# Transformer decoder block: gated mixer, ReLU-feature cross-attention, top-2 mixture of experts

A Trainium2 kernel in raw Bass, and a series of changes to it. Each change is traced through the code, then its result is given.

The kernel runs a decoder block over four batches of 512 positions. A first loop over the batches normalises, mixes through a gated convolution over `v_hist`, and builds the key-value products `kvw_hi` and `kvw_lo`. After it `project` gives the folded query weights that replace `feat_hi` and `feat_lo`, and `attention` takes sixteen heads per batch while the expert weights are split into high and low parts. Tokens are then routed to two experts each, multiplied block by block, and added back. Each engine has its own instruction stream, ordered by counting semaphores; SBUF of the closed stack `first` is reused by the expert weights and by `second`.

## The inputs

The reference program's inputs, by name, type and shape:

~~~text
x: float32 [4, 512, 128]
ctx_1024: float32 [4, 77, 128]
L0_attn_Wu: float32 [256, 128]
L0_attn_bu: float32 [256]
L0_attn_Wv: float32 [256, 128]
L0_attn_bv: float32 [256]
L0_attn_Wo: float32 [128, 256]
L0_attn_bo: float32 [128]
L0_attn_zero: float32 [8, 1]
L0_attn_pos: float32 [8, 255]
L0_xattn_Wq: float32 [128, 16, 64]
L0_xattn_Wk: float32 [128, 16, 64]
L0_xattn_Wv: float32 [128, 16, 64]
L0_xattn_Wo: float32 [16, 64, 128]
L0_xattn_proj: float32 [128, 64]
L0_ffn_router_w: float32 [8, 128]
L0_ffn_w_gate: float32 [8, 256, 128]
L0_ffn_w_up: float32 [8, 256, 128]
L0_ffn_w_down: float32 [8, 128, 256]
~~~

## The kernel

This version passes the check below. Parts that the changes do not touch are left out, as marked.

~~~python
import concourse.bass as bass
from concourse import mybir
from contextlib import ExitStack
F32 = mybir.dt.float32
F32R = mybir.dt.float32r
BF16 = mybir.dt.bfloat16
I32 = mybir.dt.int32
U32 = mybir.dt.uint32
ALU = mybir.AluOpType
ACT = mybir.ActivationFunctionType
AX = mybir.AxisListType
P = 128
NB = 4
POS = 512
TPB = POS // P
TILES = NB * TPB
D1 = 256
MH, MHD = 8, 32
CTX = 77
H, DH, M = 16, 64, 128
HA = P + 2
G = 4
NG = H // G
UNITS = H // 2
LAG = 3
E, HID = 8, 256
TOKENS = NB * POS
TOPK = 2
CAP = TOKENS
ROW = P + 2
PAD_ROW = E * CAP
BLOCKS = 40
RING = 8
EBITS = 3
LN_EPS = 1e-5
RMS_EPS = 1e-8
RELU_EPS = 1e-3
RATIO = float(M) ** -0.5
NO_DEST = TOPK * TOKENS
def decoder_kernel(nc, x, ctxT, wuv, bu, bv, woaT, bo, coef, wkv, wqo, projT, router, wgu, wd,
                   out, xs, ys):
    with ExitStack() as ctx:
        def sb(name, shape, dt=F32, stack=ctx):
            return stack.enter_context(nc.sbuf_tensor(name, shape, dt))
        def sem(name):
            return ctx.enter_context(nc.semaphore(name))
        X = sb("X", [P, TILES, P])
        y2T_hi = sb("y2T_hi", [P, NB, POS], F32R)
        y2T_lo = sb("y2T_lo", [P, NB, POS], F32R)
        feat_hi = sb("feat_hi", [P, H * M], F32R)
        feat_lo = sb("feat_lo", [P, H * M], F32R)
        kvw_hi = sb("kvw_hi", [P, NB, H * HA], F32R)
        kvw_lo = sb("kvw_lo", [P, NB, H * HA], F32R)
        router_sb = sb("router_sb", [P, E])
        outT = sb("outT", [P, POS])
        y2 = sb("y2", [P, TPB, P])
        ident = sb("ident", [P, P])
        stats = sb("stats", [P, TILES, 6])
        moments = sb("moments", [P, TILES, 2])
        moments_b = sb("moments_b", [P, TPB, 2])
        rstd = sb("rstd", [P, TPB])
        var_eps = sb("var_eps", [P, TPB])
        p_mhalf = sb("p_mhalf", [P, TILES])
        iota_e = sb("iota_e", [P, E])
        tri = sb("tri", [P, E, E])
        before = sb("before", [P, P], BF16)
        ones_bf = sb("ones_bf", [P, P], BF16)
        dest = sb("dest", [P, NB, TOPK, TPB], I32)
        seq = sb("seq", [1, BLOCKS])
        pad_row = sb("pad_row", [P, ROW])
        base = sb("base", [P, E])
        table = sb("table", [1, BLOCKS], I32)
        word_of = sb("word_of", [1, BLOCKS // RING], I32)
        shifts = sb("shifts", [1, BLOCKS // RING, RING])
        with ExitStack() as first:
            def sa(name, shape, dt=F32):
                return sb(name, shape, dt, first)
            projT_sb = sa("projT_sb", [DH, M])
            wkv_sb = sa("wkv_sb", [P, H, P])
            wqo_sb = sa("wqo_sb", [P, H, P])
            wvo_hi = sa("wvo_hi", [P, H * P], F32R)
            wvo_lo = sa("wvo_lo", [P, H * P], F32R)
            ctxT_sb = sa("ctxT_sb", [P, NB * CTX])
            ctxT_hi = sa("ctxT_hi", [P, NB * CTX], F32R)
            ctxT_lo = sa("ctxT_lo", [P, NB * CTX], F32R)
            kp = sa("kp", [CTX, 2, G * M])
            vw = sa("vw", [CTX, 2, G, HA])
            wuv_hi = sa("wuv_hi", [P, 2 * D1], F32R)
            wuv_lo = sa("wuv_lo", [P, 2 * D1], F32R)
            woa_sb = sa("woa_sb", [P, 2, P])
            woa_hi = sa("woa_hi", [P, 2, P], F32R)
            woa_lo = sa("woa_lo", [P, 2, P], F32R)
            bias_v = sa("bias_v", [P, 2])
            bias_u = sa("bias_u", [P, 2])
            bias_o = sa("bias_o", [P, 1])
            coef_sb = sa("coef_sb", [P, 2, NB])
            xn = sa("xn", [P, TPB, P])
            xnT_hi = sa("xnT_hi", [P, POS], F32R)
            xnT_lo = sa("xnT_lo", [P, POS], F32R)
            v_hist = sa("v_hist", [P, NB, 2, POS])
            u_sb = sa("u_sb", [P, 2, POS])
            acc = sa("acc", [P, 2, 2, POS])
            wuv_sb = acc[:, 1, 0, :]
            o_hi = sa("o_hi", [P, 2, POS], F32R)
            o_lo = sa("o_lo", [P, 2, POS], F32R)
            ln1 = sa("ln1", [P, 9, TILES])
            p_half = sa("p_half", [P, TILES])
            p_mone = sa("p_mone", [P, TILES])
        V_EPS, RSTD, STD, RMS, INV, SCALE, ONE_RSTD, NEG_SHIFT, SHIFT = range(9)
        wgu_hi = sb("wgu_hi", [P, E, 2 * HID], F32R)
        wgu_lo = sb("wgu_lo", [P, E, 2 * HID], F32R)
        wd_hi = sb("wd_hi", [P, E, HID], F32R)
        wd_lo = sb("wd_lo", [P, E, HID], F32R)
        with ExitStack() as second:
            def sc(name, shape, dt=F32):
                return sb(name, shape, dt, second)
            relu_z = sc("relu_z", [P, 2, POS])
            q = sc("q", [P, 2, POS])
            q_hi = sc("q_hi", [P, 4, POS], F32R)
            q_lo = sc("q_lo", [P, 4, POS], F32R)
            rden = sc("rden", [P, 2, TPB])
            wgu_raw = sc("wgu_raw", [P, 2, 2 * HID])
            wd_raw = sc("wd_raw", [P, 2, HID])
            rows = sc("rows", [P, TOPK, TPB, ROW])
            y3T = sc("y3T", [P, POS])
            l_max = sc("l_max", [P, TPB])
            l_sub = sc("l_sub", [P, TPB, E])
            l_exp = sc("l_exp", [P, TPB, E])
            l_sum = sc("l_sum", [P, TPB])
            prob = sc("prob", [P, TPB, E])
            top_v = sc("top_v", [P, TPB, 8])
            top_i = sc("top_i", [P, TPB, 8], U32)
            top_f = sc("top_f", [P, TPB, TOPK])
            chosen = sc("chosen", [P, TPB, TOPK, E])
            taken = sc("taken", [P, TPB, E], BF16)
# ... lines 136 to 160 left out
        bank = [ctx.enter_context(nc.psum_tensor(f"bank{i}", [P, POS], F32)) for i in range(2)]
        num = ctx.enter_context(nc.psum_tensor("num", [P, TPB, POS], F32))
        bank += [num[:, i, :] for i in range(4)]
        bank += [ctx.enter_context(nc.psum_tensor(f"bank{i}", [P, POS], F32)) for i in (6, 7)]
# ... lines 165 to 215 left out
        def t_job(kind, n):
            order = [("xn", 0)]
            for m in range(1, NB):
                order += [("xn", m), ("out", m - 1), ("y2", m - 1)]
            order += [("out", NB - 1), ("y2", NB - 1)]
            return order.index((kind, n))
        def split_matmul(ps, a_hi, a_lo, b_hi, b_lo, start=True, stop=True):
            nc.tensor.matmul(ps, a_hi, b_hi, start=start, stop=False)
            nc.tensor.matmul(ps, a_hi, b_lo, start=False, stop=False)
            return nc.tensor.matmul(ps, a_lo, b_hi, start=False, stop=stop)
        def batch(t, n):
            return t[:, n, :] if isinstance(n, int) else t[:, bass.ds(n, 1), :].rearrange("p a c -> p (a c)")
        def tile_of(n, t):
            return X[:, TPB * n + t, :] if isinstance(n, int) else \
                X[:, bass.ds(n * TPB + t, 1), :].rearrange("p a c -> p (a c)")
        xs_blocks = xs.rearrange("(a p) c -> p a c", p=P)
        x_view = x.rearrange("n (t p) d -> n p t d", p=P)
        out_view = out.rearrange("n (t p) d -> n p t d", p=P)
        ys_view = ys.rearrange("(k n t p) d -> k n p t d", k=TOPK, n=NB, p=P)
        FILL_ROWS = xs_blocks.shape[1]
        CONSTS = 16 + RING
        PE_OUT, PE_Y2, ACT_Y2, DVE_Y2, POOL_LN2 = 1, 5, 5, 2, 2
        POOL_NORM = 3
        SCATTER = (13, 13, 14, 15)
        LATE_LO = (13, 14, 15)
        EARLY_LO = H - len(LATE_LO)
        DVE_NORM = 1
        DVE_ROUTE = (3, 4, 5, 5, 6, 6, 7, 7, 9, 9)
        ACT_Y3 = 6
        ACT_EXP = 8
        PE_Y3, PE_LOGITS, PE_RANKS = 6, 7, 12
        ROUTE_STEPS = 24
        TAKEN_STEP = 16
        FILLS = 3 * 16
        TABLE_STEPS = 17
        LN1_STEPS = 10
        tx_bank, gu_bank, th_bank, dn_bank = bank[6:8], bank[0:2], bank[2:4], bank[4:6]
        def wait_past(eng, semaphore, value):
            if not isinstance(value, int) or value > 0:
                eng.wait_ge(semaphore, value)
        def wait_lo(eng, n, h):
            if h < 0:
                n, h = n - 1, h + H
            if isinstance(n, int) and n < 0:
                return
            if h in LATE_LO:
                eng.wait_ge(q_lo_late, n * len(LATE_LO) + LATE_LO.index(h) + 1)
            else:
                eng.wait_ge(q_lo_done, n * EARLY_LO + h + 1)
        def over_batches(eng, body, end):
            body(0, None)
            with eng.Fori(1, NB) as n:
                body(n, n - 1)
            end()
        def wait_alone(eng, semaphore, value):
            eng.wait_ge(semaphore, value)
            if not isinstance(value, int):
                eng.sem_inc(waits_passed, 1)
# ... lines 274 to 294 left out
        def _(sp):
# ... lines 296 to 299 left out
            sp.dma_start(wqo_sb[:, :, :], wqo).then_inc(ld_wqo, 16)
            sp.dma_start(wuv_sb, wuv).then_inc(ld_wuv, 16)
            for dst, src in ((bias_v[:, :], bv), (bias_u[:, :], bu), (bias_o[:, :], bo), (coef_sb[:, :, :], coef)):
                sp.dma_start(dst, src).then_inc(ld_small, 16)
# ... lines 304 to 306 left out
            for a in range(0, FILL_ROWS, 43):
                sp.dma_start(xs_blocks[:, a:a + 43, :],
                             pad_row[:, :].unsqueeze(1).broadcast_to([P, 43, ROW])).then_inc(filled, 16)
            sp.wait_ge(wq_lo_done, NG)
            sp.wait_ge(o_full, NB)
            sp.wait_ge(ks_free, UNITS * NB)
            for e in range(E):
                if e >= 2:
                    sp.wait_ge(moe_split, 2 * (e - 1))
                sp.dma_start(wgu_raw[:, e % 2, :], wgu[:, e, :]).then_inc(ld_moe[e % 2], 16)
                sp.dma_start(wd_raw[:, e % 2, :], wd[:, e, :]).then_inc(ld_moe[e % 2], 16)
            sp.wait_ge(table_step, TABLE_STEPS - 3)
            sp.wait_ge(sent, 16 * TOPK * TPB * NB)
# ... lines 320 to 341 left out
        def _(pool):
            g = nc.gpsimd
            made = []
            def const(ins):
                ins.then_inc(consts, 1)
                made.append(ins)
# ... lines 348 to 396 left out
            def split(dst_hi, dst_lo, src, done, count):
                g.tensor_copy(dst_hi, src).then_inc(done, 1)
                pool.wait_ge(done, count + 1)
                g.tensor_tensor(dst_lo, src, dst_hi, ALU.subtract).then_inc(done, 1)
            pool.wait_ge(ld_woa, 16)
            split(woa_hi[:, :, :], woa_lo[:, :, :], woa_sb[:, :, :], woa_split, 0)
            def ln_rstd(var_ap, step_sem, count):
                g.tensor_scalar(var_eps[:, :], var_ap, LN_EPS, None, ALU.add).then_inc(step_sem, 1)
                pool.wait_ge(step_sem, count + 1)
                g.tensor_tensor(rstd[:, :], var_eps[:, :], p_mhalf[:, 0:TPB], ALU.pow).then_inc(step_sem, 1)
            def ln2(n):
                pool.wait_ge(ln2_moments, TPB * (n + 1))
                ln_rstd(moments_b[:, :, 1], ln2_step, 2 * n)
            for n in range(NB):
# ... lines 411 to 417 left out
                if n + 1 < NB:
                    pool.wait_ge(t_full, t_job("xn", n) + 1)
                    for t in range(TPB * (n + 1), TPB * (n + 2)):
                        g.tensor_scalar(xn[:, t % TPB, :], X[:, t, :], moments[:, t, 0:1], ln1[:, SCALE, t:t + 1],
                                        ALU.subtract, ALU.mult).then_inc(xn_done, 1)
                if n:
                    ln2(n - 1)
                pool.wait_ge(o_hi_done, n + 1)
                g.tensor_tensor(o_lo[:, :, :], acc[:, n % 2, :, :], o_hi[:, :, :], ALU.subtract).then_inc(o_lo_done, 1)
            pool.wait_ge(filled, FILLS)
            def third_norm(m):
                wait_alone(pool, ln3_moments, m * TPB + TPB)
                g.tensor_scalar(var_eps[:, :], moments_b[:, :, 1], LN_EPS, None, ALU.add).then_inc(ln3_step, 1)
                if not isinstance(m, int) or m > 0:
                    wait_alone(pool, sent, m * 16 * TOPK * TPB)
                pool.wait_ge(ln3_step, m * 2 + 1)
                g.tensor_tensor(rstd[:, :], var_eps[:, :], p_mhalf[:, 0:TPB], ALU.pow).then_inc(ln3_step, 1)
                g.tensor_copy(rows[:, :, :, P].bitcast(I32),
                              batch4(dest, m).rearrange("p a k t -> p (a k) t")).then_inc(dest_done, 1)
            def batch4(t, m):
                return t[:, m:m + 1, :, :] if isinstance(m, int) else t[:, bass.ds(m, 1), :, :]
# ... lines 439 to 448 left out
            def attention(n, m):
                for k in range(H):
                    if m is None and k == POOL_LN2:
                        ln2(NB - 1)
                    if m is not None and k == POOL_NORM:
                        third_norm(m)
                    for t in range(TPB):
                        if m is not None and k == SCATTER[t]:
                            scatter(m, t)
                    if k not in LATE_LO:
                        f = n * H + k
                        pool.wait_ge(q_hi_done, f + 1)
                        wait_past(pool, num_done, (f - 3) * TPB)
                        g.tensor_tensor(q_lo[:, k % 4, :], q[:, k % 2, :], q_hi[:, k % 4, :], ALU.subtract).then_inc(q_lo_done, 1)
                    if m is None and k % 2 == 0:
                        e = k // 2
                        pool.wait_ge(moe_hi_done, 2 * e + 2)
                        g.tensor_tensor(wgu_lo[:, e, :], wgu_raw[:, e % 2, :], wgu_hi[:, e, :], ALU.subtract).then_inc(moe_split, 1)
                        g.tensor_tensor(wd_lo[:, e, :], wd_raw[:, e % 2, :], wd_hi[:, e, :], ALU.subtract).then_inc(moe_split, 1)
            def last_routing():
                third_norm(NB - 1)
                for t in range(TPB):
                    scatter(NB - 1, t)
                pool.wait_ge(sent, NB * 16 * TOPK * TPB)
                pool.sem_inc(waits_passed, 1)
            over_batches(pool, attention, last_routing)
            def take_meta(s, j, turn):
                wait_alone(pool, ld_xb[j], turn * 16 + 16)
# ... lines 477 to 486 left out
        def _(act):
# ... lines 488 to 490 left out
            a.preload_act_table(ACT.Silu)
            def copy(dst, src, **kw):
                return a.activation(dst, src, ACT.Copy, **kw)
            for g in range(NG):
                act.wait_ge(wk_full, g + 1)
                copy(feat_hi[:, POS * g:POS * (g + 1)], fold_bank[g], scale=RATIO).then_inc(wk_hi_done, 1)
            act.wait_ge(ld_ctx, 16)
            copy(ctxT_hi[:, :], ctxT_sb[:, :]).then_inc(ctx_hi_done, 1)
            for g in range(NG):
                act.wait_ge(wvo_full, g + 1)
                copy(wvo_hi[:, POS * g:POS * (g + 1)], fold_bank[g]).then_inc(wvo_hi_done, 1)
            act.wait_ge(ld_wuv, 16)
            copy(wuv_hi[:, :], wuv_sb).then_inc(wuv_hi_done, 1)
            act.wait_ge(ld_small, 16 * 5)
            act.wait_ge(consts, CONSTS)
            def y2T_high(n):
                act.wait_ge(t_full, t_job("y2", n) + 1)
                copy(y2T_hi[:, n, :], t_bank).then_inc(y2T_hi_done, 1)
            def mixer_output(n):
                act.wait_ge(o_full, n + 1)
                if n:
                    act.wait_ge(t_full, t_job("out", n - 1) + 1)
                a.activation(outT[:, :], o_bank, ACT.Identity, bias=bias_o[:, 0:1]).then_inc(outT_done, 1)
            for n in range(NB):
                def values(i):
                    f = NG * n + i
                    act.wait_ge(vw_full, f + 1)
                    if f >= 2:
                        act.wait_ge(ks_full, 2 * (f - 1))
                    copy(vw[:, i % 2, :, 0:P], kv_bank[1][0:CTX, :].rearrange("p (h d) -> p h d", h=G)).then_inc(vw_done, 1)
                def kvw_high(u):
                    act.wait_ge(ks_full, UNITS * n + u + 1)
                    copy(kvw_hi[:, n, 2 * HA * u:2 * HA * (u + 1)], ks_bank[u % 2][:, 0:2 * HA]).then_inc(ks_hi_done, 1)
                values(0)
                act.wait_ge(t_full, t_job("xn", n) + 1)
                if n:
                    act.wait_ge(uv_full, 4 * n)
                copy(xnT_hi[:, :], t_bank).then_inc(xnT_hi_done, 1)
                values(1)
                for i in range(4):
# ... lines 531 to 533 left out
                    dst, bias = (v_hist[:, n, i, :], bias_v) if i < 2 else (u_sb[:, i - 2, :], bias_u)
                    a.activation(dst, uv_bank[i % 2], ACT.Silu, bias=bias[:, i % 2:i % 2 + 1]).then_inc(uv_evac, 1)
                    if n and i == 0:
                        mixer_output(n - 1)
                kvw_high(0)
                kvw_high(1)
                values(2)
                kvw_high(2)
                kvw_high(3)
                values(3)
                kvw_high(4)
                kvw_high(5)
                kvw_high(6)
                kvw_high(7)
                if n:
                    y2T_high(n - 1)
                act.wait_ge(o_prod, n + 1)
                if n:
                    act.wait_ge(o_full, n)
                copy(o_hi[:, :, :], acc[:, n % 2, :, :]).then_inc(o_hi_done, 1)
            for g in range(NG):
                if g == 2:
                    mixer_output(NB - 1)
                act.wait_ge(wq_full, g + 1)
                copy(feat_hi[:, POS * g:POS * (g + 1)], uv_bank[g % 2],
                     scale=RATIO).then_inc(wq_hi_done, 1)
            a.preload_act_table(ACT.Exp)
            act.wait_ge(ks_free, UNITS * NB)
            act.wait_ge(wq_lo_done, NG)
            def q_high(f, slot):
                act.wait_ge(q_done, f + 1)
                wait_past(act, num_done, (f - 3) * TPB)
                copy(q_hi[:, slot % 4, :], q[:, slot % 2, :]).then_inc(q_hi_done, 1)
            def turned_rows(m):
                act.wait_ge(tb_full, m + 1)
                copy(y3T[:, :], t_bank).then_inc(y3T_done, 1)
            def second_rows(m):
                act.wait_ge(y3_done, m * TPB + TPB)
                copy(rows[:, 1, :, 0:P], rows[:, 0, :, 0:P]).then_inc(y3_twice, 1)
            def exponentials(m):
                act.wait_ge(route, m * ROUTE_STEPS + 3)
                a.activation(l_exp[:, :, :], l_sub[:, :, :], ACT.Exp).then_inc(exp_done, 1)
            def attention(n, m):
                for k in range(H):
                    f = n * H + k
                    act.wait_ge(z_full, f + 1)
                    wait_past(act, q_done, f - 1)
                    a.activation(relu_z[:, k % 2, :], z_bank[k % 2], ACT.Relu).then_inc(relu_done, 1)
                    if k or m is not None:
                        q_high(f - 1, (k - 1) % H)
                    wait_lo(act, n, k - 2)
                    act.wait_ge(relu_done, f + 1)
                    copy(q[:, k % 2, :], relu_z[:, k % 2, :], bias=RELU_EPS).then_inc(q_done, 1)
                    if m is None and k % 2 == 0:
                        e = k // 2
                        act.wait_ge(ld_moe[e % 2], 32 * (e // 2 + 1))
                        copy(wgu_hi[:, e, :], wgu_raw[:, e % 2, :]).then_inc(moe_hi_done, 1)
                        copy(wd_hi[:, e, :], wd_raw[:, e % 2, :]).then_inc(moe_hi_done, 1)
                    if m is None and k == ACT_Y2:
                        y2T_high(NB - 1)
                    if m is not None and k == ACT_Y3:
                        turned_rows(m)
                        second_rows(m)
                    if m is not None and k == ACT_EXP:
                        exponentials(m)
            def last_routing():
                q_high(NB * H - 1, H - 1)
                turned_rows(NB - 1)
                second_rows(NB - 1)
                exponentials(NB - 1)
            over_batches(act, attention, last_routing)
            a.preload_act_table(ACT.Silu)
            def x_high(s, j, turn):
                act.wait_ge(tx_full, s + 1)
                copy(xT_hi[:, j, :], tx_bank[j % 2][:, 0:P]).then_inc(xT_hi_done, 1)
            def gate(s, j, turn):
                act.wait_ge(gu_full, s + 1)
                a.activation(silu_g[:, j % 2, :], gu_bank[j % 2][:, 0:HID], ACT.Silu).then_inc(silu_done, 1)
            def h_high(s, j, turn):
                act.wait_ge(th_full, s + 1)
                copy(hT_hi[:, j % 2, :], th_bank[j % 2][:, 0:HID]).then_inc(hT_hi_done, 1)
            def weigh(s, j, turn):
                act.wait_ge(dn_full, s + 1)
                act.wait_ge(meta_done, s + 1)
                a.activation(yo[:, j, :], dn_bank[j % 2][:, 0:P], ACT.Copy,
                             scale=meta[:, j, 1:2].bitcast(F32)).then_inc(yo_done, 1)
            pipeline(act, [(0, x_high), (1, gate), (2, h_high), (3, weigh)])
        @block.vector
        def _(dve):
            v = nc.vector
            def lo(dst, src, hi, scale=1.0, op=ALU.mult):
                return v.scalar_tensor_tensor(dst, src, scale, hi, op, ALU.subtract)
            def first_moments(n):
# ... lines 627 to 632 left out
            def wk_low(g):
                dve.wait_ge(wk_hi_done, g + 1)
                part = slice(POS * g, POS * (g + 1))
                lo(feat_lo[:, part], fold_bank[g], feat_hi[:, part], RATIO).then_inc(wk_lo_done, 1)
            def wvo_low(g):
                dve.wait_ge(wvo_hi_done, g + 1)
                part = slice(POS * g, POS * (g + 1))
                lo(wvo_lo[:, part], fold_bank[g], wvo_hi[:, part]).then_inc(wvo_lo_done, 1)
            first_moments(0)
            wk_low(0)
# ... lines 643 to 646 left out
            dve.wait_ge(ctx_hi_done, 1)
            lo(ctxT_lo[:, :], ctxT_sb[:, :], ctxT_hi[:, :]).then_inc(ctx_lo_done, 1)
            first_moments(2)
            wvo_low(0)
# ... lines 651 to 654 left out
            dve.wait_ge(wuv_hi_done, 1)
            lo(wuv_lo[:, :], wuv_sb, wuv_hi[:, :]).then_inc(wuv_lo_done, 1)
            dve.wait_ge(ln1_step, LN1_STEPS + 2)
            for t in range(TPB):
                v.tensor_scalar(xn[:, t, :], X[:, t, :], moments[:, t, 0:1], ln1[:, SCALE, t:t + 1],
                                ALU.subtract, ALU.mult).then_inc(xn_done, 1)
            steps = [0]
            def conv(ins):
                steps[0] += 1
                ins.then_inc(conv_step, 1)
            def residual(n):
                dve.wait_ge(t_full, t_job("out", n) + 1)
                dve.wait_ge(shortcut_done, TPB * (n + 1))
                part = X[:, TPB * n:TPB * (n + 1), :].rearrange("p t c -> p (t c)")
                v.tensor_tensor(part, part, t_bank, ALU.add).then_inc(t_free, 1)
                dve.wait_ge(t_free, t_job("out", n) + 1)
                for t in range(TPB):
# ... lines 672 to 674 left out
                    v.bn_aggr(moments_b[:, t, :], stats[:, t, :]).then_inc(ln2_moments, 1)
            def second_norm(n):
                dve.wait_ge(ln2_step, 2 * (n + 1))
                for t in range(TPB):
                    v.tensor_scalar(y2[:, t, :], X[:, TPB * n + t, :], moments_b[:, t, 0:1], rstd[:, t:t + 1],
                                    ALU.subtract, ALU.mult).then_inc(y2_done, 1)
            def y2T_low(n):
                dve.wait_ge(y2T_hi_done, n + 1)
                lo(y2T_lo[:, n, :], t_bank, y2T_hi[:, n, :]).then_inc(t_free, 1)
            for n in range(NB):
                def keys(i):
                    f = NG * n + i
                    dve.wait_ge(kp_full, f + 1)
                    if f >= 2:
                        dve.wait_ge(ks_full, 2 * (f - 1))
                    v.tensor_scalar(kp[:, i % 2, :], kv_bank[0][0:CTX, :], 0.0, RELU_EPS, ALU.max, ALU.add).then_inc(kp_done, 1)
                def kvw_low(u):
                    dve.wait_ge(ks_hi_done, UNITS * n + u + 1)
                    part = slice(2 * HA * u, 2 * HA * (u + 1))
                    lo(kvw_lo[:, n, part], ks_bank[u % 2][:, 0:2 * HA], kvw_hi[:, n, part]).then_inc(ks_free, 1)
                def convolve(m):
                    for j in range(2):
                        if m == n:
                            conv(v.tensor_scalar(acc[:, n % 2, j, :], v_hist[:, 0, j, :], coef_sb[:, j, m:m + 1], None, ALU.mult))
                        else:
                            dve.wait_ge(conv_step, steps[0] - 1)
                            conv(v.scalar_tensor_tensor(acc[:, n % 2, j, :], v_hist[:, n - m, j, :], coef_sb[:, j, m:m + 1],
                                                        acc[:, n % 2, j, :], ALU.mult, ALU.add))
                keys(0)
                dve.wait_ge(xnT_hi_done, n + 1)
                lo(xnT_lo[:, :], t_bank, xnT_hi[:, :]).then_inc(t_free, 1)
                keys(1)
                if n >= 2:
# ... lines 708 to 720 left out
                keys(3)
                if n:
                    second_norm(n - 1)
                kvw_low(4)
                kvw_low(5)
                dve.wait_ge(uv_evac, 4 * n + 4)
                convolve(0)
                kvw_low(6)
                kvw_low(7)
                if n:
                    y2T_low(n - 1)
                dve.wait_ge(conv_step, steps[0])
                v.tensor_tensor(acc[:, n % 2, :, :], acc[:, n % 2, :, :], u_sb[:, :, :], ALU.mult).then_inc(o_prod, 1)
            def wq_low(g):
                dve.wait_ge(wq_hi_done, g + 1)
                part = slice(POS * g, POS * (g + 1))
                lo(feat_lo[:, part], uv_bank[g % 2], feat_hi[:, part], RATIO).then_inc(wq_lo_done, 1)
            for g in range(NG):
                wq_low(g)
            v.memset(l_max[:, :], 0.0).then_inc(route, 1)
            def over(ap, dim, shape):
                return ap.unsqueeze(dim).broadcast_to(shape)
            logits = o_bank[:, 0:TPB * E].rearrange("p (t e) -> p t e", e=E)
            rank = o_bank[:, 64:64 + TPB * E].rearrange("p (t e) -> p t e", e=E)
            total = o_bank[:, 128:128 + E]
            def weighted_sum(n, h):
                f = n * H + h
                dve.wait_ge(num_done, f * TPB + TPB)
# ... lines 749 to 762 left out
            def third_norm(m):
                dve.wait_ge(ln3_step, m * 2 + 2)
                for t in range(TPB):
                    v.tensor_scalar(rows[:, 0, t, 0:P], tile_of(m, t), moments_b[:, t, 0:1], rstd[:, t:t + 1],
                                    ALU.subtract, ALU.mult).then_inc(y3_done, 1)
            def routing(m):
                count = [0]
# ... lines 770 to 775 left out
                def softmax_start():
                    dve.wait_ge(logits_full, m + 1)
                    step(lambda: v.tensor_reduce(l_max[:, :], logits, AX.X, ALU.max), False)
                    step(lambda: v.tensor_tensor(l_sub[:, :, :], logits, over(l_max[:, :], 2, e3), ALU.subtract))
                def softmax_sum():
                    dve.wait_ge(exp_done, m + 1)
                    step(lambda: v.tensor_reduce(l_sum[:, :], l_exp[:, :, :], AX.X, ALU.add), False)
                    step(lambda: v.reciprocal(l_sum[:, :], l_sum[:, :]))
                def softmax_end():
                    step(lambda: v.tensor_tensor(prob[:, :, :], l_exp[:, :, :], over(l_sum[:, :], 2, e3), ALU.mult))
                def top():
                    for t in range(TPB):
                        step(lambda: v.max(top_v[:, t, :], prob[:, t, :]), t == 0)
                def top_index():
                    for t in range(TPB):
                        step(lambda: v.max_index(top_i[:, t, :], top_v[:, t, :], prob[:, t, :]), t == 0)
                def choose():
                    step(lambda: v.tensor_copy(top_f[:, :, :], top_i[:, :, 0:TOPK]))
                    step(lambda: v.tensor_tensor(chosen[:, :, :, :], over(top_f[:, :, :], 3, ke),
                                                 iota_e[:, :].unsqueeze(1).unsqueeze(1).broadcast_to(ke), ALU.is_equal))
                def take():
                    step(lambda: v.tensor_tensor(taken[:, :, :], chosen[:, :, 0, :], chosen[:, :, 1, :], ALU.add))
                    step(lambda: v.tensor_tensor(w_sum[:, :], top_v[:, :, 0], top_v[:, :, 1], ALU.add), False)
                def weights():
                    step(lambda: v.reciprocal(w_sum[:, :], w_sum[:, :]))
                    step(lambda: v.tensor_tensor(rows[:, :, :, P + 1].rearrange("p k t -> p t k"), top_v[:, :, 0:TOPK],
                                                 over(w_sum[:, :], 2, kk), ALU.mult))
                def slots():
                    dve.wait_ge(rank_full, m + 1)
                    step(lambda: v.tensor_tensor(slot_e[:, :, :], rank, over(base[:, :], 1, e3), ALU.add), False)
                    step(lambda: v.tensor_tensor(slot_k[:, :, :, :], chosen[:, :, :, :], over(slot_e[:, :, :], 2, ke), ALU.mult))
# ... lines 807 to 812 left out
            def attention(n, m):
# ... lines 814 to 816 left out
                for k in range(H):
                    if k + 2 in LATE_LO:
                        low_part(n, k + 2)
                    if m is None and k == 0:
                        residual(NB - 1)
                    weighted_sum(n, k)
                    if m is None and k == 0:
                        second_norm(NB - 1)
                    if m is None and k == DVE_Y2:
                        y2T_low(NB - 1)
                    if m is not None:
                        if k == DVE_NORM:
                            third_norm(m)
                        for at, step in steps:
                            if at == k:
                                step()
            def low_part(n, h):
                f = n * H + h
                dve.wait_ge(q_hi_done, f + 1)
                wait_past(dve, num_done, (f - 3) * TPB)
                v.tensor_tensor(q_lo[:, h % 4, :], q[:, h % 2, :], q_hi[:, h % 4, :], ALU.subtract).then_inc(q_lo_late, 1)
            def last_routing():
                third_moments(NB - 1)
                third_norm(NB - 1)
                for step in routing(NB - 1):
                    step()
            over_batches(dve, attention, last_routing)
            tcount = [0]
            def tstep(ins):
                tcount[0] += 1
                ins.then_inc(table_step, 1)
                dve.wait_ge(table_step, tcount[0])
# ... lines 849 to 882 left out
            def x_low(s, j, turn):
                dve.wait_ge(xT_hi_done, s + 1)
                lo(xT_lo[:, j, :], tx_bank[j % 2][:, 0:P], xT_hi[:, j, :]).then_inc(xT_lo_done, 1)
            def hidden(s, j, turn):
                dve.wait_ge(silu_done, s + 1)
                v.tensor_tensor(hid[:, j % 2, :], gu_bank[j % 2][:, HID:2 * HID], silu_g[:, j % 2, :], ALU.mult).then_inc(hid_done, 1)
            def h_low(s, j, turn):
                dve.wait_ge(hT_hi_done, s + 1)
                lo(hT_lo[:, j % 2, :], th_bank[j % 2][:, 0:HID], hT_hi[:, j % 2, :]).then_inc(hT_lo_done, 1)
            pipeline(dve, [(0, x_low), (1, hidden), (2, h_low)])
            for n in range(NB):
                dve.wait_ge(ld_y[n], 16 * TOPK)
                part = X[:, TPB * n:TPB * (n + 1), :].rearrange("p t c -> p (t c)")
                for k in range(TOPK):
                    v.tensor_tensor(part, part, y_back[:, k, n, :], ALU.add).then_inc(add_step, 1)
                    if k == 0:
                        dve.wait_ge(add_step, 2 * n + 1)
        @block.tensor
        def _(pe):
            def transposes(dst, srcs):
                for i, src in enumerate(srcs):
                    last = nc.tensor.transpose(dst[:, P * i:P * (i + 1)], src, ident[:, :])
                return last
            pe.wait_ge(ld_proj, 16)
            def project(ps, w, g):
                for h in range(G * g, G * (g + 1)):
                    last = nc.tensor.matmul(ps[:, M * (h % G):M * (h % G + 1)], w[0:DH, h, :], projT_sb[:, :],
                                            start=True, stop=True)
                return last
# ... lines 912 to 921 left out
            def turn(kind, n):
                if t_job(kind, n):
                    pe.wait_ge(t_free, t_job(kind, n))
            def out_back(n):
                pe.wait_ge(outT_done, n + 1)
                turn("out", n)
                transposes(t_bank, [outT[:, P * t:P * (t + 1)] for t in range(TPB)]).then_inc(t_full, 1)
            def mixer_out(n):
                pe.wait_ge(o_lo_done, n + 1)
                if n == 0:
                    pe.wait_ge(woa_split, 2)
                else:
                    pe.wait_ge(outT_done, n)
                for j in range(2):
                    last = split_matmul(o_bank, woa_hi[:, j, :], woa_lo[:, j, :], o_hi[:, j, :], o_lo[:, j, :],
                                        start=j == 0, stop=j == 1)
                last.then_inc(o_full, 1)
            def y2_back(n):
                pe.wait_ge(y2_done, TPB * (n + 1))
                turn("y2", n)
                transposes(t_bank, [y2[:, t, :] for t in range(TPB)]).then_inc(t_full, 1)
            for n in range(NB):
                c_hi, c_lo = (c[:, CTX * n:CTX * (n + 1)] for c in (ctxT_hi, ctxT_lo))
                def context(i):
# ... lines 946 to 949 left out
                    if f:
                        pe.wait_ge(kp_done, f)
                    split_matmul(kv_bank[0][0:CTX, :], c_hi, c_lo, feat_hi[:, part], feat_lo[:, part]).then_inc(kp_full, 1)
                    if n == 0:
                        pe.wait_ge(wvo_lo_done, i + 1)
                    if f:
                        pe.wait_ge(vw_done, f)
                    split_matmul(kv_bank[1][0:CTX, :], c_hi, c_lo, wvo_hi[:, part], wvo_lo[:, part]).then_inc(vw_full, 1)
                def kvw(u):
                    job = UNITS * n + u
                    if job >= 2:
                        pe.wait_ge(ks_free, job - 1)
                    pe.wait_ge(kp_done, NG * n + u // 2 + 1)
                    pe.wait_ge(vw_done, NG * n + u // 2 + 1)
                    for i in range(2):
                        h = 2 * (u % 2) + i
                        last = nc.tensor.matmul(ks_bank[u % 2][:, HA * i:HA * (i + 1)], kp[:, (u // 2) % 2, M * h:M * (h + 1)],
                                                vw[:, (u // 2) % 2, h, :], start=True, stop=True)
                    last.then_inc(ks_full, 1)
# ... lines 969 to 980 left out
                for i in range(4):
                    if 4 * n + i >= 2:
                        pe.wait_ge(uv_evac, 4 * n + i - 1)
                    w = slice(P * ((i + 2) % 4), P * ((i + 2) % 4 + 1))
                    split_matmul(uv_bank[i % 2], wuv_hi[:, w], wuv_lo[:, w], xnT_hi[:, :], xnT_lo[:, :]).then_inc(uv_full, 1)
                    if n and i == 0:
                        mixer_out(n - 1)
# ... lines 988 to 994 left out
                context(3)
                kvw(4)
                kvw(5)
                if n:
                    y2_back(n - 1)
                kvw(6)
                kvw(7)
            pe.wait_ge(uv_evac, 4 * NB)
            for g in range(NG):
                if g == 2:
                    mixer_out(NB - 1)
                if g >= 2:
                    pe.wait_ge(wq_lo_done, g - 1)
                project(uv_bank[g % 2], wqo_sb, g).then_inc(wq_full, 1)
            pe.wait_ge(wq_lo_done, NG)
            pe.wait_ge(ks_free, UNITS * NB)
            def features(n, h):
                wait_past(pe, relu_done, n * H + h - 1)
                part = slice(M * h, M * (h + 1))
                split_matmul(z_bank[h % 2], feat_hi[:, part], feat_lo[:, part], batch(y2T_hi, n), batch(y2T_lo, n)
                             ).then_inc(z_full, 1)
            def numerators(n, h):
                f = n * H + h
                wait_lo(pe, n, h)
                kh, kl = (batch(k[:, :, HA * h:HA * (h + 1)], n) for k in (kvw_hi, kvw_lo))
                for t in range(TPB):
                    part = slice(P * t, P * (t + 1))
                    if t % 2 == 0:
                        wait_past(pe, att_done, (f - 2) * TPB + t + 2)
                    split_matmul(num[:, 2 * (h % 2) + t // 2, HA * (t % 2):HA * (t % 2 + 1)], q_hi[:, h % 4, part], q_lo[:, h % 4, part], kh, kl).then_inc(num_done, 1)
            def turn_rows(m):
                pe.wait_ge(y3_done, m * TPB + TPB)
                transposes(t_bank, [rows[:, 0, t, 0:P] for t in range(TPB)]).then_inc(tb_full, 1)
# ... lines 1028 to 1045 left out
                last.then_inc(rank_full, 1)
            def attention(n, m):
                for k in range(H):
                    features(n, k)
                    if k >= LAG:
                        numerators(n, k - LAG)
                    elif m is not None:
                        numerators(m, k - LAG + H)
                    if m is None:
                        if k == PE_OUT:
                            out_back(NB - 1)
                        if k == PE_Y2:
                            y2_back(NB - 1)
                        if k == H - 1:
                            pe.wait_ge(t_free, 3 * NB)
                    else:
                        if k == PE_Y3:
                            turn_rows(m)
                        if k == PE_LOGITS:
# ... lines 1065 to 1067 left out
            def last_routing():
                for h in range(H - LAG, H):
                    numerators(NB - 1, h)
                turn_rows(NB - 1)
                router_logits(NB - 1)
                ranks(NB - 1)
            over_batches(pe, attention, last_routing)
            pe.wait_ge(table_step, TABLE_STEPS)
            pe.wait_ge(moe_split, 2 * E)
            def turn_x(s, j, turn, offset):
                pe.wait_ge(ld_xb[j], turn * 16 + 16)
# ... lines 1079 to 1106 left out
            def load_experts(i):
                words[:] = [pe.value_load(word_of[0:1, bass.ds(w, 1)]) if not isinstance(w, int) or 0 <= w < BLOCKS // RING
                            else None for w in (i - 1, i)]
            def expert(offset):
                word = words[0] if offset < 0 else words[1]
                return ((word >> (EBITS * (offset % RING))) & (E - 1)).with_bounds(min_val=0, max_val=E - 1)
            def batch_r(t, e):
                return t[:, bass.ds(e, 1), :].rearrange("p a c -> p (a c)")
            pipeline(pe, [(0, turn_x), (1, gate_up), (2, turn_h), (3, down)], load_experts)
def kernel(**inputs):
# ... lines 1117 to 1139 left out
    for name, a in arrays.items():
        feed["in_" + name] = np.ascontiguousarray(a)
        args.append(nc.dram_tensor("in_" + name, a.shape, F32, kind="ExternalInput").ap())
    out = nc.dram_tensor("out", (NB, POS, P), F32, kind="ExternalOutput").ap()
    dispatched = nc.dram_tensor("dispatched", (PAD_ROW + P, ROW), F32, kind="Internal").ap()
    expert_out = nc.dram_tensor("expert_out", (TOPK * TOKENS, P), F32, kind="Internal").ap()
# ... lines 1146 to 1149 left out
~~~

## The check

Each version is built for the chip and then run in the instruction-level simulator with its race detector on. The run must end, and the outputs must be finite and agree with the reference within bounds. A version can fail by a data race (a PSUM bank conflict among them), a semaphore race, a deadlock, NaN or inf, wrong values, a read of memory that it has not written, or a refusal by the build. The simulator fills memory that was never written with NaN and refuses most reads of bytes that still belong to an earlier tile.

## Change 1, to the kernel above

~~~diff
--- before.py
+++ after.py
@@ -59,6 +59,7 @@
         moments = sb("moments", [P, TILES, 2])
         moments_b = sb("moments_b", [P, TPB, 2])
         rstd = sb("rstd", [P, TPB])
+        l_max = sb("l_max", [P, TPB])
         var_eps = sb("var_eps", [P, TPB])
         p_mhalf = sb("p_mhalf", [P, TILES])
         iota_e = sb("iota_e", [P, E])
@@ -75,6 +76,13 @@
         with ExitStack() as first:
             def sa(name, shape, dt=F32):
                 return sb(name, shape, dt, first)
+            woa_hi = sa("woa_hi", [P, 2, P], F32R)
+            woa_lo = sa("woa_lo", [P, 2, P], F32R)
+            bias_o = sa("bias_o", [P, 1])
+            acc = sa("acc", [P, 2, 2, POS])
+            wuv_sb = acc[:, 1, 0, :]
+            o_hi = sa("o_hi", [P, 2, POS], F32R)
+            o_lo = sa("o_lo", [P, 2, POS], F32R)
             projT_sb = sa("projT_sb", [DH, M])
             wkv_sb = sa("wkv_sb", [P, H, P])
             wqo_sb = sa("wqo_sb", [P, H, P])
@@ -88,21 +96,14 @@
             wuv_hi = sa("wuv_hi", [P, 2 * D1], F32R)
             wuv_lo = sa("wuv_lo", [P, 2 * D1], F32R)
             woa_sb = sa("woa_sb", [P, 2, P])
-            woa_hi = sa("woa_hi", [P, 2, P], F32R)
-            woa_lo = sa("woa_lo", [P, 2, P], F32R)
             bias_v = sa("bias_v", [P, 2])
             bias_u = sa("bias_u", [P, 2])
-            bias_o = sa("bias_o", [P, 1])
             coef_sb = sa("coef_sb", [P, 2, NB])
             xn = sa("xn", [P, TPB, P])
             xnT_hi = sa("xnT_hi", [P, POS], F32R)
             xnT_lo = sa("xnT_lo", [P, POS], F32R)
             v_hist = sa("v_hist", [P, NB, 2, POS])
             u_sb = sa("u_sb", [P, 2, POS])
-            acc = sa("acc", [P, 2, 2, POS])
-            wuv_sb = acc[:, 1, 0, :]
-            o_hi = sa("o_hi", [P, 2, POS], F32R)
-            o_lo = sa("o_lo", [P, 2, POS], F32R)
             ln1 = sa("ln1", [P, 9, TILES])
             p_half = sa("p_half", [P, TILES])
             p_mone = sa("p_mone", [P, TILES])
@@ -123,7 +124,6 @@
             wd_raw = sc("wd_raw", [P, 2, HID])
             rows = sc("rows", [P, TOPK, TPB, ROW])
             y3T = sc("y3T", [P, POS])
-            l_max = sc("l_max", [P, TPB])
             l_sub = sc("l_sub", [P, TPB, E])
             l_exp = sc("l_exp", [P, TPB, E])
             l_sum = sc("l_sum", [P, TPB])
@@ -234,7 +234,8 @@
         ys_view = ys.rearrange("(k n t p) d -> k n p t d", k=TOPK, n=NB, p=P)
         FILL_ROWS = xs_blocks.shape[1]
         CONSTS = 16 + RING
-        PE_OUT, PE_Y2, ACT_Y2, DVE_Y2, POOL_LN2 = 1, 5, 5, 2, 2
+        PE_MIXER, PE_OUT, PE_Y2, ACT_Y2, DVE_Y2, POOL_LN2 = 1, 2, 6, 6, 3, 2
+        SPLIT = (3, 4, 6, 7, 9, 10, 12, 13)
         POOL_NORM = 3
         SCATTER = (13, 13, 14, 15)
         LATE_LO = (13, 14, 15)
@@ -460,8 +461,8 @@
                         pool.wait_ge(q_hi_done, f + 1)
                         wait_past(pool, num_done, (f - 3) * TPB)
                         g.tensor_tensor(q_lo[:, k % 4, :], q[:, k % 2, :], q_hi[:, k % 4, :], ALU.subtract).then_inc(q_lo_done, 1)
-                    if m is None and k % 2 == 0:
-                        e = k // 2
+                    if m is None and k in SPLIT:
+                        e = SPLIT.index(k)
                         pool.wait_ge(moe_hi_done, 2 * e + 2)
                         g.tensor_tensor(wgu_lo[:, e, :], wgu_raw[:, e % 2, :], wgu_hi[:, e, :], ALU.subtract).then_inc(moe_split, 1)
                         g.tensor_tensor(wd_lo[:, e, :], wd_raw[:, e % 2, :], wd_hi[:, e, :], ALU.subtract).then_inc(moe_split, 1)
@@ -511,6 +512,9 @@
                 if n:
                     act.wait_ge(t_full, t_job("out", n - 1) + 1)
                 a.activation(outT[:, :], o_bank, ACT.Identity, bias=bias_o[:, 0:1]).then_inc(outT_done, 1)
+            def wq_high(g):
+                act.wait_ge(wq_full, g + 1)
+                copy(feat_hi[:, POS * g:POS * (g + 1)], uv_bank[g % 2], scale=RATIO).then_inc(wq_hi_done, 1)
             for n in range(NB):
                 def values(i):
                     f = NG * n + i
@@ -552,8 +556,6 @@
                     act.wait_ge(o_full, n)
                 copy(o_hi[:, :, :], acc[:, n % 2, :, :]).then_inc(o_hi_done, 1)
             for g in range(NG):
-                if g == 2:
-                    mixer_output(NB - 1)
                 act.wait_ge(wq_full, g + 1)
                 copy(feat_hi[:, POS * g:POS * (g + 1)], uv_bank[g % 2],
                      scale=RATIO).then_inc(wq_hi_done, 1)
@@ -584,11 +586,13 @@
                     wait_lo(act, n, k - 2)
                     act.wait_ge(relu_done, f + 1)
                     copy(q[:, k % 2, :], relu_z[:, k % 2, :], bias=RELU_EPS).then_inc(q_done, 1)
-                    if m is None and k % 2 == 0:
-                        e = k // 2
+                    if m is None and k in SPLIT:
+                        e = SPLIT.index(k)
                         act.wait_ge(ld_moe[e % 2], 32 * (e // 2 + 1))
                         copy(wgu_hi[:, e, :], wgu_raw[:, e % 2, :]).then_inc(moe_hi_done, 1)
                         copy(wd_hi[:, e, :], wd_raw[:, e % 2, :]).then_inc(moe_hi_done, 1)
+                    if m is None and k == PE_MIXER:
+                        mixer_output(NB - 1)
                     if m is None and k == ACT_Y2:
                         y2T_high(NB - 1)
                     if m is not None and k == ACT_Y3:
@@ -1001,8 +1005,6 @@
                 kvw(7)
             pe.wait_ge(uv_evac, 4 * NB)
             for g in range(NG):
-                if g == 2:
-                    mixer_out(NB - 1)
                 if g >= 2:
                     pe.wait_ge(wq_lo_done, g - 1)
                 project(uv_bank[g % 2], wqo_sb, g).then_inc(wq_full, 1)
@@ -1052,6 +1054,8 @@
                     elif m is not None:
                         numerators(m, k - LAG + H)
                     if m is None:
+                        if k == PE_MIXER:
+                            mixer_out(NB - 1)
                         if k == PE_OUT:
                             out_back(NB - 1)
                         if k == PE_Y2:
~~~

The change defers the last batch's `mixer_out` and `mixer_output` to `attention`, reorders the `first` buffers, makes `l_max` permanent and steps the expert split by `SPLIT`. Two things are to be checked: whether `woa_hi`, `woa_lo`, `bias_o`, `o_hi` and `o_lo` are last read before `wgu_hi` and `wgu_lo` are written over them, and whether the waits on `o_full`, `outT_done`, `t_full` and `moe_split` form no cycle.

`first` is closed before `wgu_hi` is allocated, so both start at one offset. Per partition `woa_hi` and `woa_lo` take 2,048 bytes, exactly `wgu_hi[:, 0, :]`; `bias_o`, `acc`, `o_hi` and `o_lo` follow, about 18.4 KB in all, while `relu_z` starts 49,152 bytes in. The scalar engine writes expert 0 at step 3. At step 1 `mixer_output(NB - 1)` has read `bias_o` and passed `o_full` 4, which the last matmul of `mixer_out` raises after awaiting `o_lo_done` 4. Pool's `wgu_lo` writes await `moe_hi_done`. All five buffers are read first.

`mixer_out` at step 1 needs `o_lo_done` 4 and `outT_done` 3, both from the batch loops. Its `o_full` 4 leads to `outT_done` 4, then `out_back` at step 2 raises `t_full` 11 for `residual`.

From expert 2 on, the load of expert `e` awaits `moe_split` `2 * (e - 1)`, which Pool completes with expert `e - 2`, three steps earlier in `SPLIT`. That Pool step needs `q_hi_done` from only one scalar step further. Every wait points backwards, so no circle closes.

Verdict: it passes the check.

Result: the version passed the check.

## Change 2, on top of change 1

~~~diff
--- before.py
+++ after.py
@@ -59,7 +59,6 @@
         moments = sb("moments", [P, TILES, 2])
         moments_b = sb("moments_b", [P, TPB, 2])
         rstd = sb("rstd", [P, TPB])
-        l_max = sb("l_max", [P, TPB])
         var_eps = sb("var_eps", [P, TPB])
         p_mhalf = sb("p_mhalf", [P, TILES])
         iota_e = sb("iota_e", [P, E])
@@ -76,13 +75,6 @@
         with ExitStack() as first:
             def sa(name, shape, dt=F32):
                 return sb(name, shape, dt, first)
-            woa_hi = sa("woa_hi", [P, 2, P], F32R)
-            woa_lo = sa("woa_lo", [P, 2, P], F32R)
-            bias_o = sa("bias_o", [P, 1])
-            acc = sa("acc", [P, 2, 2, POS])
-            wuv_sb = acc[:, 1, 0, :]
-            o_hi = sa("o_hi", [P, 2, POS], F32R)
-            o_lo = sa("o_lo", [P, 2, POS], F32R)
             projT_sb = sa("projT_sb", [DH, M])
             wkv_sb = sa("wkv_sb", [P, H, P])
             wqo_sb = sa("wqo_sb", [P, H, P])
@@ -96,14 +88,21 @@
             wuv_hi = sa("wuv_hi", [P, 2 * D1], F32R)
             wuv_lo = sa("wuv_lo", [P, 2 * D1], F32R)
             woa_sb = sa("woa_sb", [P, 2, P])
+            woa_hi = sa("woa_hi", [P, 2, P], F32R)
+            woa_lo = sa("woa_lo", [P, 2, P], F32R)
             bias_v = sa("bias_v", [P, 2])
             bias_u = sa("bias_u", [P, 2])
+            bias_o = sa("bias_o", [P, 1])
             coef_sb = sa("coef_sb", [P, 2, NB])
             xn = sa("xn", [P, TPB, P])
             xnT_hi = sa("xnT_hi", [P, POS], F32R)
             xnT_lo = sa("xnT_lo", [P, POS], F32R)
             v_hist = sa("v_hist", [P, NB, 2, POS])
             u_sb = sa("u_sb", [P, 2, POS])
+            acc = sa("acc", [P, 2, 2, POS])
+            wuv_sb = acc[:, 1, 0, :]
+            o_hi = sa("o_hi", [P, 2, POS], F32R)
+            o_lo = sa("o_lo", [P, 2, POS], F32R)
             ln1 = sa("ln1", [P, 9, TILES])
             p_half = sa("p_half", [P, TILES])
             p_mone = sa("p_mone", [P, TILES])
@@ -124,6 +123,7 @@
             wd_raw = sc("wd_raw", [P, 2, HID])
             rows = sc("rows", [P, TOPK, TPB, ROW])
             y3T = sc("y3T", [P, POS])
+            l_max = sc("l_max", [P, TPB])
             l_sub = sc("l_sub", [P, TPB, E])
             l_exp = sc("l_exp", [P, TPB, E])
             l_sum = sc("l_sum", [P, TPB])
@@ -512,9 +512,6 @@
                 if n:
                     act.wait_ge(t_full, t_job("out", n - 1) + 1)
                 a.activation(outT[:, :], o_bank, ACT.Identity, bias=bias_o[:, 0:1]).then_inc(outT_done, 1)
-            def wq_high(g):
-                act.wait_ge(wq_full, g + 1)
-                copy(feat_hi[:, POS * g:POS * (g + 1)], uv_bank[g % 2], scale=RATIO).then_inc(wq_hi_done, 1)
             for n in range(NB):
                 def values(i):
                     f = NG * n + i
~~~

The change returns `woa_hi`, `woa_lo`, `bias_o`, `acc`, `o_hi`, `o_lo` and `l_max` to their earlier places in the allocation order and drops the definition of `wq_high`. Two things are to be checked: whether the memset of `l_max` touches no bytes of `acc` still to be read, and whether `woa_hi`, `woa_lo` and `bias_o` are intact when `attention` runs the last `mixer_out` and `mixer_output`.

From the start of `first`, the buffers ahead of `acc` take about 79,080 bytes per partition, so `acc[:, 1, 1, :]` covers about 85,220 to 87,270. Over the same memory the four expert buffers take 49,152 bytes and `relu_z` through `y3T` 36,960, which puts `l_max` at 86,112, inside it. Batch 3 uses `acc[:, 1, :, :]`, and Pool's subtraction into `o_lo` reads it after `o_hi_done` 4.

`v.memset(l_max[:, :], 0.0)` follows `wq_low(3)`, which awaits `wq_hi_done` 4, which follows `wq_full` 4. `project` awaits only `uv_evac` and `wq_lo_done`. The sole wait for `o_lo_done` 4 is in `mixer_out(NB - 1)`, now at step 1 of `attention`. The vector engine's last count from Pool is `ln2_step` 6, raised before that subtraction. The memset can overwrite `acc` while Pool reads it.

`woa_hi`, `woa_lo` and `bias_o` lie under `relu_z` (49,152 to 53,248), written from step 0, so the deferred mixer's operands are lost too. That write needs `z_full` 1, issued only after `wq_low(3)` raises `wq_lo_done` 4; the memset directly follows `wq_low(3)` and is met first.

Verdict: it fails with a data race.

Result: the version failed with a data race.

~~~text
RaceCondition: Single-core race (core 0)
WRITE(l_max) without proper synchronization with prior op READ(acc) which is Pool instruction #91, but this WRITE is only synchronized with Pool instructions through #90.
Prior Instruction I-563 :  PL TensorTensor wait:S[o_hi_done]>=4 out=[dt.float32r@o_lo_set:[[1024, 128], [1, 1024]]] in=[dt.float32@acc_set+1024:[[2048, 128], [1, 1024]], dt.float32r@o_hi_set:[[1024, 128], [1, 1024]]] op=AluOpType.subtract  update:S[o_lo_done]++1
Current Instruction I-2133 : DVE Memset out=[dt.float32@l_max_set:[[4, 128], [1, 4]]] mode=Const constant=0  update:S[route]++1
~~~

## Change 3, on top of change 1

~~~diff
--- before.py
+++ after.py
@@ -236,6 +236,7 @@
         CONSTS = 16 + RING
         PE_MIXER, PE_OUT, PE_Y2, ACT_Y2, DVE_Y2, POOL_LN2 = 1, 2, 6, 6, 3, 2
         SPLIT = (3, 4, 6, 7, 9, 10, 12, 13)
+        DVE_SPLIT = tuple(k - 2 for k in SPLIT)
         POOL_NORM = 3
         SCATTER = (13, 13, 14, 15)
         LATE_LO = (13, 14, 15)
@@ -461,11 +462,6 @@
                         pool.wait_ge(q_hi_done, f + 1)
                         wait_past(pool, num_done, (f - 3) * TPB)
                         g.tensor_tensor(q_lo[:, k % 4, :], q[:, k % 2, :], q_hi[:, k % 4, :], ALU.subtract).then_inc(q_lo_done, 1)
-                    if m is None and k in SPLIT:
-                        e = SPLIT.index(k)
-                        pool.wait_ge(moe_hi_done, 2 * e + 2)
-                        g.tensor_tensor(wgu_lo[:, e, :], wgu_raw[:, e % 2, :], wgu_hi[:, e, :], ALU.subtract).then_inc(moe_split, 1)
-                        g.tensor_tensor(wd_lo[:, e, :], wd_raw[:, e % 2, :], wd_hi[:, e, :], ALU.subtract).then_inc(moe_split, 1)
             def last_routing():
                 third_norm(NB - 1)
                 for t in range(TPB):
@@ -549,16 +545,17 @@
                 kvw_high(5)
                 kvw_high(6)
                 kvw_high(7)
+                if n == NB - 1:
+                    wq_high(0)
+                    wq_high(1)
                 if n:
                     y2T_high(n - 1)
                 act.wait_ge(o_prod, n + 1)
                 if n:
                     act.wait_ge(o_full, n)
                 copy(o_hi[:, :, :], acc[:, n % 2, :, :]).then_inc(o_hi_done, 1)
-            for g in range(NG):
-                act.wait_ge(wq_full, g + 1)
-                copy(feat_hi[:, POS * g:POS * (g + 1)], uv_bank[g % 2],
-                     scale=RATIO).then_inc(wq_hi_done, 1)
+            wq_high(2)
+            wq_high(3)
             a.preload_act_table(ACT.Exp)
             act.wait_ge(ks_free, UNITS * NB)
             act.wait_ge(wq_lo_done, NG)
@@ -685,6 +682,10 @@
             def y2T_low(n):
                 dve.wait_ge(y2T_hi_done, n + 1)
                 lo(y2T_lo[:, n, :], t_bank, y2T_hi[:, n, :]).then_inc(t_free, 1)
+            def wq_low(g):
+                dve.wait_ge(wq_hi_done, g + 1)
+                part = slice(POS * g, POS * (g + 1))
+                lo(feat_lo[:, part], uv_bank[g % 2], feat_hi[:, part], RATIO).then_inc(wq_lo_done, 1)
             for n in range(NB):
                 def keys(i):
                     f = NG * n + i
@@ -731,16 +732,15 @@
                 convolve(0)
                 kvw_low(6)
                 kvw_low(7)
+                if n == NB - 1:
+                    wq_low(0)
+                    wq_low(1)
                 if n:
                     y2T_low(n - 1)
                 dve.wait_ge(conv_step, steps[0])
                 v.tensor_tensor(acc[:, n % 2, :, :], acc[:, n % 2, :, :], u_sb[:, :, :], ALU.mult).then_inc(o_prod, 1)
-            def wq_low(g):
-                dve.wait_ge(wq_hi_done, g + 1)
-                part = slice(POS * g, POS * (g + 1))
-                lo(feat_lo[:, part], uv_bank[g % 2], feat_hi[:, part], RATIO).then_inc(wq_lo_done, 1)
-            for g in range(NG):
-                wq_low(g)
+            wq_low(2)
+            wq_low(3)
             v.memset(l_max[:, :], 0.0).then_inc(route, 1)
             def over(ap, dim, shape):
                 return ap.unsqueeze(dim).broadcast_to(shape)
@@ -828,6 +828,11 @@
                         second_norm(NB - 1)
                     if m is None and k == DVE_Y2:
                         y2T_low(NB - 1)
+                    if m is None and k in DVE_SPLIT:
+                        e = DVE_SPLIT.index(k)
+                        dve.wait_ge(moe_hi_done, 2 * e + 2)
+                        v.tensor_tensor(wgu_lo[:, e, :], wgu_raw[:, e % 2, :], wgu_hi[:, e, :], ALU.subtract).then_inc(moe_split, 1)
+                        v.tensor_tensor(wd_lo[:, e, :], wd_raw[:, e % 2, :], wd_hi[:, e, :], ALU.subtract).then_inc(moe_split, 1)
                     if m is not None:
                         if k == DVE_NORM:
                             third_norm(m)
@@ -1005,6 +1010,8 @@
                 kvw(7)
             pe.wait_ge(uv_evac, 4 * NB)
             for g in range(NG):
+                if g == 2:
+                    mixer_out(NB - 1)
                 if g >= 2:
                     pe.wait_ge(wq_lo_done, g - 1)
                 project(uv_bank[g % 2], wqo_sb, g).then_inc(wq_full, 1)
@@ -1054,8 +1061,6 @@
                     elif m is not None:
                         numerators(m, k - LAG + H)
                     if m is None:
-                        if k == PE_MIXER:
-                            mixer_out(NB - 1)
                         if k == PE_OUT:
                             out_back(NB - 1)
                         if k == PE_Y2:
~~~

The change moves the expert low parts from Pool to the vector engine at `DVE_SPLIT`, runs `wq_high` and `wq_low` for groups 0 and 1 inside the last batch, and returns `mixer_out` to the projection loop. Two things are to be checked: whether the waits on `moe_hi_done`, `moe_split`, `wq_lo_done` and `o_lo_done` form no cycle, and whether `context` has finished with `feat_hi` and `feat_lo` before the early writes.

`project` for groups 0 and 1 needs `uv_evac` 16 and no `wq_lo_done`. It feeds `wq_high` and `wq_low` for both groups; behind those come `o_prod` 4, `o_hi_done` 4 and Pool's `o_lo_done` 4, which `mixer_out` awaits before group 2. Groups 2 and 3 await `wq_lo_done` 1 and 2 from those same `wq_low` calls.

`DVE_SPLIT` is (1, 2, 4, 5, 7, 8, 10, 11). For `e` from 2 on, the scalar step `s = SPLIT[e]` needs a load released by `moe_split` `2 * (e - 1)`, complete with expert `e - 2` at vector step `s - 5`. That step awaits the numerators of PE step `s - 2` and `moe_hi_done` from scalar step `s - 3`. All lie behind `s`, as does scalar step 6, which `y2T_low` at vector step 3 awaits before steps 4 and later, so no circle closes.

On PE, `context(3)` of the last batch stands before `kvw(4)` and so before every `project`. `wq_full` 1 rides on a later matmul, and the Trainium skill, "TensorE: Matmul & The Clock Gate", states that matmuls complete in program order. `wq_high(0)` therefore writes `feat_hi` after its last read by `context`, and `wq_low(0)` writes `feat_lo` after `wq_hi_done` 1.

Verdict: it passes the check.

Result: the version passed the check.

## Change 4, on top of change 3

~~~diff
--- before.py
+++ after.py
@@ -554,8 +554,10 @@
                 if n:
                     act.wait_ge(o_full, n)
                 copy(o_hi[:, :, :], acc[:, n % 2, :, :]).then_inc(o_hi_done, 1)
-            wq_high(2)
-            wq_high(3)
+            for g in range(NG):
+                act.wait_ge(wq_full, g + 1)
+                copy(feat_hi[:, POS * g:POS * (g + 1)], uv_bank[g % 2],
+                     scale=RATIO).then_inc(wq_hi_done, 1)
             a.preload_act_table(ACT.Exp)
             act.wait_ge(ks_free, UNITS * NB)
             act.wait_ge(wq_lo_done, NG)
@@ -1010,8 +1012,6 @@
                 kvw(7)
             pe.wait_ge(uv_evac, 4 * NB)
             for g in range(NG):
-                if g == 2:
-                    mixer_out(NB - 1)
                 if g >= 2:
                     pe.wait_ge(wq_lo_done, g - 1)
                 project(uv_bank[g % 2], wqo_sb, g).then_inc(wq_full, 1)
@@ -1061,6 +1061,8 @@
                     elif m is not None:
                         numerators(m, k - LAG + H)
                     if m is None:
+                        if k == PE_MIXER:
+                            mixer_out(NB - 1)
                         if k == PE_OUT:
                             out_back(NB - 1)
                         if k == PE_Y2:
~~~

The change replaces the calls `wq_high(2)` and `wq_high(3)` by a loop over all `NG` groups and moves the last `mixer_out` to `PE_MIXER`. Two things are to be checked: whether the deferred `mixer_out` finds `woa_hi`, `woa_lo`, `o_hi` and `o_lo` intact, and whether each `wq_hi_done` count that `wq_low` awaits marks a copy of group `g` from `uv_bank[g % 2]`.

`woa_hi` and `woa_lo` lie under `wgu_hi[:, 0, :]`; `o_hi` and `o_lo` lie further up, under `wgu_hi` and the start of `wgu_lo`. The scalar engine first writes there at step 3, after `mixer_output` at step 1 has passed `o_full` 4, and `wgu_lo` is written past `moe_hi_done` 2. The deferred `mixer_out` finds its operands intact.

In the last batch `wq_high(0)` and `wq_high(1)` have copied groups 0 and 1, and `wq_hi_done` stands at 2. The new loop starts again at group 0. Its wait for `wq_full` 1 passes at once, and it reads `uv_bank[0]` again. `project` for group 2 writes that same bank and awaits only `wq_lo_done` 1, raised by `wq_low(0)` inside the batch. The scalar engine has seen `wq_full` 2, nothing of group 2, and PE awaits no count of this extra read before that write. PE's write and the scalar read meet in one bank unordered; the Trainium skill, "PSUM — Partial Sum Buffer", states that the hardware does not arbitrate this.

The extra copy also lifts `wq_hi_done` to 3, releasing `wq_low(2)` too early. That increment follows the read, so the bank conflict is met first.

Verdict: it fails with a data race.

Result: the version failed with a data race.

~~~text
PsumBankConflict: PSUM bank conflict (core 0): Activation READ(bank0) and the earlier PE WRITE(bank0) both use PSUM bank 0, partitions 0-31, and nothing orders them: the earlier instruction is PE instruction #310 and engine Activation is only synchronized with PE instructions through #306. Two engines may not access one 2048-byte PSUM bank within the same 32-partition quadrant at the same time, reads included and whether or not their bytes overlap (here partitions 0-127 on PE and 0-127 on Activation): the bank is one single-ported RAM per partition and the hardware does not arbitrate. On trn2 the NEFF runs to completion and NRT reports TRAINIUM_NC_ERROR_TYPE_PSUM_COLLISION (NRT_EXEC_COMPLETED_WITH_ERR, code 1004), a colliding read can return corrupted data and a colliding Activation or DVE write is mostly dropped; measured for every pairing of a PE write, an Activation read or write and a DVE read or write in one block, clean across quadrants and across banks. Order the two with a semaphore wait, or put them on different banks. (neuron-cc's scheduler fences such pairs, in a pass concourse does not run; Tile serializes the accesses to each PSUM bank.)
[cut]
~~~

## Change 5, on top of change 3

~~~diff
--- before.py
+++ after.py
@@ -462,6 +462,11 @@
                         pool.wait_ge(q_hi_done, f + 1)
                         wait_past(pool, num_done, (f - 3) * TPB)
                         g.tensor_tensor(q_lo[:, k % 4, :], q[:, k % 2, :], q_hi[:, k % 4, :], ALU.subtract).then_inc(q_lo_done, 1)
+                    if m is None and k in SPLIT:
+                        e = SPLIT.index(k)
+                        pool.wait_ge(moe_hi_done, 2 * e + 2)
+                        g.tensor_tensor(wgu_lo[:, e, :], wgu_raw[:, e % 2, :], wgu_hi[:, e, :], ALU.subtract).then_inc(moe_split, 1)
+                        g.tensor_tensor(wd_lo[:, e, :], wd_raw[:, e % 2, :], wd_hi[:, e, :], ALU.subtract).then_inc(moe_split, 1)
             def last_routing():
                 third_norm(NB - 1)
                 for t in range(TPB):
@@ -1010,8 +1015,6 @@
                 kvw(7)
             pe.wait_ge(uv_evac, 4 * NB)
             for g in range(NG):
-                if g == 2:
-                    mixer_out(NB - 1)
                 if g >= 2:
                     pe.wait_ge(wq_lo_done, g - 1)
                 project(uv_bank[g % 2], wqo_sb, g).then_inc(wq_full, 1)
@@ -1061,6 +1064,8 @@
                     elif m is not None:
                         numerators(m, k - LAG + H)
                     if m is None:
+                        if k == PE_MIXER:
+                            mixer_out(NB - 1)
                         if k == PE_OUT:
                             out_back(NB - 1)
                         if k == PE_Y2:
~~~

The change adds the expert low-part subtractions to Pool at `SPLIT`, keeps those of the vector engine at `DVE_SPLIT`, and moves the last `mixer_out` to `PE_MIXER`. Two things are to be checked: whether each `moe_split` count awaited before a reload marks the last read of that slot of `wgu_raw` and `wd_raw`, and whether the deferred `mixer_out` reads `o_hi` and `o_lo` before they are overwritten.

A reload for expert `e` awaits `moe_split` `2 * (e - 1)`, which assumes two increments per expert. Pool and the vector engine now raise two each, so Pool's pair for expert 0 can make the 2 that lets expert 2 overwrite `wgu_raw[:, 0, :]` while the vector engine's subtraction has yet to read it. This place fails.

`o_hi` and `o_lo` lie under `wgu_hi` and the start of `wgu_lo`. Both are written only from scalar step 3 on, behind `mixer_output` at step 1 and its `o_full` 4, so the deferred `mixer_out` reads them in time.

The earliest break is at `wgu_lo[:, 0, :]`. Pool writes it at step 3 and the vector engine at step 1, each behind `moe_hi_done` 2. The vector engine's newest count from Pool is `ln2_step` 8, raised at Pool's step 2, and Pool awaits no count of the vector engine's subtraction. Two writes go unordered. The reload cannot clash sooner: a count of 2 means either that both engines have already written `wgu_lo`, or that one has finished its pair and the other's next clash is that same `wgu_lo` subtraction.

Verdict: it fails with a data race.

Result: the version failed with a data race.

~~~text
RaceCondition: Single-core race (core 0)
WRITE(wgu_lo) without proper synchronization with prior op WRITE(wgu_lo) which is Pool instruction #98, but this WRITE is only synchronized with Pool instructions through #95.
Prior Instruction I-578 :  PL TensorTensor wait:S[moe_hi_done]>=2 out=[dt.float32r@wgu_lo_set:[[4096, 128], [1, 512]]] in=[dt.float32@wgu_raw_set:[[1024, 128], [1, 512]], dt.float32r@wgu_hi_set:[[4096, 128], [1, 512]]] op=AluOpType.subtract  update:S[moe_split]++1
Current Instruction I-2168 : DVE TensorTensor wait:S[moe_hi_done]>=2 out=[dt.float32r@wgu_lo_set:[[4096, 128], [1, 512]]] in=[dt.float32@wgu_raw_set:[[1024, 128], [1, 512]], dt.float32r@wgu_hi_set:[[4096, 128], [1, 512]]] op=AluOpType.subtract  update:S[moe_split]++1
~~~
